# A change to a kernel

A Trainium2 kernel in Tile for eight cores. Each change is traced through the code before it is run; then its result is given, and at the end why.

## The inputs

From the reference program:

~~~python
kernel_name = 'mk_seq_postln_d1_jaxref_r8_1ad984'
~~~

The reference program's inputs, by name, type and shape, before any split over the cores:

~~~text
L0_attn_x: bfloat16 [8, 512, 256]
L0_attn_Wq: bfloat16 [256, 256]
L0_attn_Wk: bfloat16 [64, 256]
L0_attn_Wv: bfloat16 [64, 256]
L0_attn_Wo: bfloat16 [256, 256]
L0_ffn_w_gate: bfloat16 [256, 1024]
L0_ffn_w_up: bfloat16 [256, 1024]
L0_ffn_w_down: bfloat16 [1024, 256]
~~~

## The kernel

This version passes the check below.

~~~python
import numpy as np
import ml_dtypes
import concourse.bass as bass
import concourse.tile as tile
from concourse import mybir
BF = mybir.dt.bfloat16
F32 = mybir.dt.float32
A = mybir.AluOpType
F = mybir.ActivationFunctionType
SCALE = 8.0 ** -0.5
EPS = 1e-5
S, D, H, G = 512, 256, 32, 8
SETS = [(0, 0), (0, 1), (0, 2), (1, 0), (1, 1), (1, 2), (2, 0), (2, 1)]
BLOCKS = [(0, 128), (128, 128), (256, 128), (384, 128)]
def input_shard_spec():
    return {"L0_attn_x": (("core_a", "core_b", "hbm"), None, None)}
def _consts():
    ident = np.eye(128, dtype=np.float32)
    pq = np.zeros((128, 256), np.float32)
    for i in range(3):
        for r in range(4):
            for d in range(8):
                rho, col = 32 * i + 8 * r + d, 32 * r + 8 * i + d
                pq[rho, col] = 1.0
                e, sgn = (d - 4, 1.0) if d >= 4 else (d + 4, -1.0)
                pq[32 * i + 8 * r + e, 128 + col] = sgn
    pkv = np.zeros((128, 192), np.float32)
    for g in range(G):
        for d in range(8):
            c = 8 * g + d
            pkv[c, c] = 1.0
            e, sgn = (d - 4, 1.0) if d >= 4 else (d + 4, -1.0)
            pkv[8 * g + e, 64 + c] = sgn
            pkv[64 + c, 128 + c] = 1.0
    sel = np.zeros((128, 8, 128), np.float32)
    ones = np.zeros((128, 24), np.float32)
    par_of = (np.arange(128) // 32) % 2
    ones[:, 16] = par_of == 0
    ones[:, 17] = par_of == 1
    for s, (t, i) in enumerate(SETS):
        for r in range(4):
            for d in range(8):
                sel[8 * s + d, s, 32 * r + 8 * i + d] = 1.0
                sel[64 + 8 * s + d, s, 32 * r + 8 * i + d] = 1.0
            ones[32 * r + 24 + i, 2 * s + r % 2] = 1.0
            ones[32 * r + 27 + i, 2 * s + r % 2] = 1.0
    inv = 1.0 / 10000.0 ** (np.arange(0, 8, 2, dtype=np.float32) / 8)
    fr = np.einsum("i,j->ij", np.arange(S, dtype=np.float32), inv.astype(np.float32))
    emb = np.concatenate([fr, fr], -1)
    cos = np.tile(np.cos(emb).T, (16, 1))
    sin = np.tile(np.sin(emb).T, (16, 1))
    kcs = np.concatenate([cos[:64], sin[64:]], 0)
    return ident, pq, pkv, ones, cos, sin, kcs, sel
def kernel(tc, ins, outs):
    nc = tc.nc
    out = outs[0]
    x = ins["L0_attn_x"]
    ident, pq, pkv, ones, cos, sin, kcs, sel = _consts()
    bf = ml_dtypes.bfloat16
    cat = lambda *ps: np.ascontiguousarray(np.concatenate(ps, 1))
    c_a = nc.inline_tensor(cat(ident, pkv).astype(bf), name="c_a")
    c_b = nc.inline_tensor(cat(kcs).astype(bf), name="c_b")
    c_c = nc.inline_tensor(cat(pq, cos[:, :128], sin[:, :128], sel[:, 0, :]).astype(bf), name="c_c")
    c_d = nc.inline_tensor(cat(cos[:, 128:], sin[:, 128:]).astype(bf), name="c_d")
    c_e = nc.inline_tensor(np.ascontiguousarray(sel[:, 1:].reshape(128, 896)).astype(bf), name="c_e")
    c_f = nc.inline_tensor(np.ascontiguousarray(ones), name="c_f")
    import contextlib
    with contextlib.ExitStack() as es:
        cp = es.enter_context(tc.tile_pool(name="const", bufs=1))
        wp = es.enter_context(tc.tile_pool(name="work", bufs=2))
        pp = es.enter_context(tc.tile_pool(name="probs", bufs=4))
        psS = es.enter_context(tc.tile_pool(name="psS", bufs=2, space=bass.MemoryType.PSUM))
        psM = es.enter_context(tc.tile_pool(name="psM", bufs=2, space=bass.MemoryType.PSUM))
        psF = es.enter_context(tc.tile_pool(name="psF", bufs=1, space=bass.MemoryType.PSUM))
        es.enter_context(tc.manual_schedule(engines={mybir.EngineType.PE, mybir.EngineType.Activation, mybir.EngineType.DVE, mybir.EngineType.Pool}))
        ca = cp.tile([128, 320], BF, name="ca")
        kcst = cp.tile([128, S], BF, name="kcst")
        cc_ = cp.tile([128, 640], BF, name="cc_")
        trig = cp.tile([128, 2, 384], BF, name="trig")
        selt = cp.tile([128, 7, 128], BF, name="selt")
        onesf = cp.tile([128, 24], F32, name="onesf")
        xs = cp.tile([128, 4, D], BF, name="xs")
        wq = cp.tile([96, 3, D], BF, name="wq")
        wkv = cp.tile([128, D], BF, name="wkv")
        wo = cp.tile([128, 2, D], BF, name="wo")
        wg = cp.tile([128, 2, 1024], BF, name="wg")
        wu = cp.tile([128, 2, 1024], BF, name="wu")
        wd = cp.tile([128, 2, 4, D], BF, name="wd")
        xv = x[0, :, :].rearrange("(t p) d -> p t d", p=128)
        nc.scalar.dma_start(out=ca[:], in_=c_a[:, :])
        nc.sync.dma_start(out=wkv[:64, :], in_=ins["L0_attn_Wk"][:, :])
        nc.sync.dma_start(out=wkv[64:, :], in_=ins["L0_attn_Wv"][:, :])
        nc.scalar.dma_start(out=xs[:, 0:2, :], in_=xv[:, 0:2, :])
        nc.sync.dma_start(out=xs[:, 2:4, :], in_=xv[:, 2:4, :])
        nc.scalar.dma_start(out=kcst[:], in_=c_b[:, :])
        nc.sync.dma_start(out=wq[:, 0:2, :], in_=ins["L0_attn_Wq"][0:192, :].rearrange("(t p) d -> p t d", p=96))
        nc.sync.dma_start(out=cc_[:], in_=c_c[:, :])
        nc.sync.dma_start(out=onesf[:], in_=c_f[:, :])
        nc.sync.dma_start(out=wq[:64, 2, :], in_=ins["L0_attn_Wq"][192:256, :])
        nc.sync.dma_start(out=selt[:], in_=c_e[:, :].rearrange("p (a s) -> p a s", a=7))
        nc.sync.dma_start(out=trig[:], in_=c_d[:, :].rearrange("p (a s) -> p a s", a=2))
        nc.sync.dma_start(out=wo[:], in_=ins["L0_attn_Wo"][:, :].rearrange("(t p) d -> p t d", p=128))
        nc.sync.dma_start(out=wg[:], in_=ins["L0_ffn_w_gate"][:, :].rearrange("(t p) i -> p t i", p=128))
        nc.sync.dma_start(out=wu[:], in_=ins["L0_ffn_w_up"][:, :].rearrange("(t p) i -> p t i", p=128))
        nc.sync.dma_start(out=wd[:], in_=ins["L0_ffn_w_down"][:, :].rearrange("(h j r) n -> j h r n", h=2, r=4))
        idt = ca[:, 0:128]
        pkvt = ca[:, 128:320]
        pqt = cc_[:, 0:256]
        trig0 = cc_[:, 256:512].rearrange("p (a s) -> p a s", a=2)
        sel0 = cc_[:, 512:640]
        zero = cp.tile([128, 512], BF, name="zero")
        nc.vector.memset(zero[:], 0.0)
        mhalf = cp.tile([128, 1], F32, name="mhalf")
        nc.gpsimd.memset(mhalf[:], -0.5)
        xT = cp.tile([128, 2, S], BF, name="xT")
        wqT = cp.tile([128, 3, 2, 256], BF, name="wqT")
        wkvT = cp.tile([128, 2, 192], BF, name="wkvT")
        woT = cp.tile([128, 2, D], BF, name="woT")
        QT = cp.tile([128, 3, S], BF, name="QT")
        KR = cp.tile([128, S], BF, name="KR")
        KF = cp.tile([128, 8, S], BF, name="KF")
        KP = [[cp.tile([128, S], BF, name="KP%d_%d" % (i, j)) for j in range(2)] for i in range(8)]
        V = cp.tile([128, 4, G, 9], BF, name="V")
        nc.gpsimd.memset(V[:, :, :, 8:9], 1.0)
        work = [0.0]
        def mm(o_, l_, r_, start, stop):
            nc.tensor.matmul(o_, l_, r_, start=start, stop=stop)
            n = 1
            for k in r_.shape[1:]:
                n *= k
            work[0] += n * l_.shape[0] / 128.0
        def tr(o_, i_, id_):
            nc.tensor.transpose(o_, i_, id_)
            work[0] += i_.shape[1] * i_.shape[0] / 128.0
        def warm(dst, n):
            nc.tensor.matmul(dst, zero[:, 0:128], zero[:, 0:n], start=True, stop=True)
            work[0] += n
        du = psF.tile([128, 512], F32, name="du", tag="u")
        for _ in range(6):
            warm(du[:], 512)
        pkw = psF.tile([128, 2, 192], F32, name="pkw", tag="g")
        for kt in range(2):
            mm(pkw[:, kt, :], wkv[:, kt * 128:(kt + 1) * 128], pkvt, True, True)
        nc.vector.tensor_copy(wkvT[:], pkw[:])
        pt = [psM.tile([128, 2, 256], BF, name="ptx", tag="om") for _ in range(2)]
        for hf in range(2):
            for tt in range(2):
                for kt in range(2):
                    tr(pt[hf][:, kt, tt * 128:(tt + 1) * 128], xs[:, 2 * hf + tt, kt * 128:(kt + 1) * 128], idt)
        nc.vector.tensor_copy(xT[:, :, 0:256], pt[0][:])
        nc.scalar.copy(xT[:, :, 256:512], pt[1][:])
        scA = psS.tile([128, 1024], F32, name="sc")
        scB = psS.tile([128, 1024], F32, name="sc")
        def wq_t(t, dst):
            n = 96 if t < 2 else 64
            for kt in range(2):
                mm(dst[:, kt * 256:(kt + 1) * 256], wq[:n, t, kt * 128:(kt + 1) * 128], pqt[:n, :], True, True)
        def q_mm(t, c0, cn, da, dr):
            for o_, lo in ((da, 0), (dr, 128)):
                for kt in range(2):
                    mm(o_, wqT[:, t, kt, lo:lo + 128], xT[:, kt, c0:c0 + cn], kt == 0, kt == 1)
        def q_rope(dst, pa, pr, shape, cos_, sin_):
            ta = wp.tile([128, 384], BF, name="ta")
            tb = wp.tile([128, 384], BF, name="tb")
            n = 1
            for k in shape:
                n *= k
            va, vb = ta[:, 0:n], tb[:, 0:n]
            if len(shape) == 2:
                va, vb = (v.rearrange("p (t q) -> p t q", t=shape[0]) for v in (va, vb))
            nc.vector.tensor_tensor(va, pa, cos_, op=A.mult)
            nc.vector.tensor_tensor(vb, pr, sin_, op=A.mult)
            nc.vector.tensor_tensor(dst, va, vb, op=A.add)
        pka = psF.tile([128, 512], F32, name="pka", tag="g")
        for hf in range(2):
            for kt in range(2):
                mm(pka[:, hf * 256:(hf + 1) * 256], wkvT[:, kt, 0:128], xT[:, kt, hf * 256:(hf + 1) * 256], kt == 0, kt == 1)
        for hf in range(2):
            cs = slice(hf * 256, (hf + 1) * 256)
            nc.vector.tensor_tensor(KR[:, cs], pka[:, cs], kcst[:, cs], op=A.mult)
        wq_t(0, scA[:, 0:512])
        nc.scalar.copy(wqT[:, 0].rearrange("p k c -> p (k c)"), scA[:, 0:512])
        pk = psF.tile([128, 512], F32, name="pk", tag="u")
        mm(pk[:], sel0, KR[:], True, True)
        q_mm(0, 0, 128, scB[:, 0:128], scB[:, 128:256])
        nc.scalar.activation(KP[0][0][:], pk[:], F.Identity, scale=onesf[:, 16:17], bias=onesf[:, 0:1])
        q_rope(QT[:, 0, 0:128], scB[:, 0:128], scB[:, 128:256], (128,), trig0[:, 0, :], trig0[:, 1, :])
        nc.vector.tensor_scalar(KP[0][1][:], pk[:], onesf[:, 17:18], onesf[:, 1:2], op0=A.mult, op1=A.add)
        def setup_rest():
            def kp_set(s, tag, engs):
                pk = (psM if tag == "om" else psF).tile([128, 512], F32, name="pk", tag=tag)
                mm(pk[:], selt[:, s - 1, :], KR[:], True, True)
                nc.vector.tensor_copy(KF[:, s, :], pk[:])
                for par in range(2):
                    engs[par].tensor_scalar(KP[s][par][:], KF[:, s, :], onesf[:, 16 + par:17 + par], onesf[:, 2 * s + par:2 * s + par + 1], op0=A.mult, op1=A.add)
            kp_set(1, "g", (nc.vector, nc.vector))
            pv = psM.tile([128, 4, 64], F32, name="pv", tag="om")
            for kt in range(4):
                for k2 in range(2):
                    mm(pv[:, kt, :], xT[:, k2, kt * 128:(kt + 1) * 128], wkvT[:, k2, 128:192], k2 == 0, k2 == 1)
            nc.vector.tensor_copy(V[:, :, :, 0:8], pv[:].rearrange("p k (g d) -> p k g d", g=G))
            yield
            kp_set(2, "u", (nc.vector, nc.gpsimd))
            yield
            for t in (1, 2):
                pw = psF.tile([128, 512], F32, name="pwq", tag="gu"[t - 1])
                wq_t(t, pw)
                nc.vector.tensor_copy(wqT[:, t].rearrange("p k c -> p (k c)"), pw[:])
            yield
            pa = psF.tile([128, 2, 128], F32, name="pa", tag="g")
            pr = psF.tile([128, 2, 128], F32, name="pr", tag="u")
            for t in (1, 2):
                q_mm(t, 0, 128, pa[:, t - 1, :], pr[:, t - 1, :])
            q_rope(QT[:, 1:3, 0:128], pa[:], pr[:], (2, 128), *(trig0[:, k:k + 1, :].to_broadcast([128, 2, 128]) for k in range(2)))
            yield
            tag = ["g", "u"]
            def rest_q(t):
                pa = psF.tile([128, 384], F32, name="pa", tag="g")
                pr = psF.tile([128, 384], F32, name="pr", tag="u")
                q_mm(t, 128, 384, pa[:], pr[:])
                q_rope(QT[:, t, 128:512], pa[:], pr[:], (384,), trig[:, 0, :], trig[:, 1, :])
            for step in (3, "q0", 4, "q1", 5, 6, "q2", 7):
                if isinstance(step, int):
                    kp_set(step, "om", (nc.gpsimd, nc.gpsimd))
                else:
                    rest_q(int(step[1]))
                yield
            pt = psM.tile([128, 2, D], BF, name="pto", tag="om")
            for kt in range(2):
                for ot in range(2):
                    tr(pt[:, kt, ot * 128:(ot + 1) * 128], wo[:, ot, kt * 128:(kt + 1) * 128], idt)
            nc.vector.tensor_copy(woT[:], pt[:])
        def scores_exp(b0, bn, heads, pad):
            nh = len(heads)
            sc = psS.tile([128, 1024], F32, name="sc")
            scv = sc[:].rearrange("p (h k q) -> p h k q", h=nh, k=4)
            half = nh // 2
            if pad > 0:
                warm(sc[:, 0:pad], pad)
            for kt in range(4):
                for j in range(half):
                    for jj in (j, j + half):
                        s, r = divmod(heads[jj], 4)
                        p = 64 * (r // 2)
                        mm(scv[:, jj, kt, :], KP[s][r % 2][p:p + 64, kt * 128:(kt + 1) * 128],
                           QT[p:p + 64, SETS[s][0], b0:b0 + bn], True, True)
            pr = pp.tile([128, 1024], BF, name="pr")
            nc.scalar.activation(pr[:], sc[:], F.Exp, scale=SCALE)
            return pr[:].rearrange("p (h k q) -> p h k q", h=nh, k=4)
        def av(o, pr, heads, bn):
            for j, h in enumerate(heads):
                for kt in range(4):
                    mm(o[:bn, h, :], pr[:, j, kt, :], V[:, kt, h // 4, :], kt == 0, kt == 3)
        def layernorm(dst, y, bn):
            st = wp.tile([128, 6], F32, name="st")
            mv = wp.tile([128, 2], F32, name="mv")
            ve = wp.tile([128, 1], F32, name="ve")
            rs = wp.tile([128, 1], F32, name="rs")
            nc.vector.bn_stats(st[:bn, :], y)
            nc.vector.bn_aggr(mv[:bn, :], st[:bn, :])
            nc.vector.tensor_scalar(ve[:bn, :], mv[:bn, 1:2], EPS, None, op0=A.add)
            nc.gpsimd.tensor_tensor(rs[:bn, :], ve[:bn, :], mhalf[:bn, :], op=A.pow)
            nc.vector.tensor_scalar(dst, y, mv[:bn, 0:1], rs[:bn, :], op0=A.subtract, op1=A.mult)
        def post(bi, o):
            b0, bn = BLOCKS[bi]
            last = bi == len(BLOCKS) - 1
            def gap(n=1):
                if not last:
                    for _ in range(n):
                        yield
            rd = wp.tile([128, H], F32, name="rd")
            on = wp.tile([128, H, 8], BF, name="on")
            nc.vector.reciprocal(rd[:bn, :], o[:bn, :, 8])
            nc.vector.tensor_tensor(on[:bn], o[:bn, :, 0:8], rd[:bn, :].unsqueeze(2).to_broadcast([bn, H, 8]), op=A.mult)
            yield from gap(2)
            onf = on[:].rearrange("p h d -> p (h d)")
            pt = psM.tile([128, 2, 128], BF, name="pt2", tag="om")
            for kt in range(2):
                tr(pt[:, kt, :bn], onf[:bn, kt * 128:(kt + 1) * 128], idt[:bn, :bn])
            oT = wp.tile([128, 2, 128], BF, name="oT")
            nc.vector.tensor_copy(oT[:, :, :bn], pt[:, :, :bn])
            yield from gap()
            pw = psM.tile([128, D], F32, name="pwo", tag="om")
            for kt in range(2):
                mm(pw[:bn, :], oT[:, kt, :bn], woT[:, kt, :], kt == 0, kt == 1)
            y = wp.tile([128, D], F32, name="y")
            tt, p0 = divmod(b0, 128)
            nc.vector.tensor_tensor(y[:bn, :], pw[:bn, :], xs[p0:p0 + bn, tt, :], op=A.add)
            x1 = wp.tile([128, D], BF, name="x1", bufs=3)
            layernorm(x1[:bn, :], y[:bn, :], bn)
            yield from gap(3)
            pt = psM.tile([128, 2, 128], BF, name="pt3", tag="om")
            for kt in range(2):
                tr(pt[:, kt, :bn], x1[:bn, kt * 128:(kt + 1) * 128], idt[:bn, :bn])
            x1T = wp.tile([128, 2, 128], BF, name="x1T")
            nc.vector.tensor_copy(x1T[:, :, :bn], pt[:, :, :bn])
            yield from gap()
            hs = []
            def up_half(pool_tile, w, hf, r0):
                for r in (r0, r0 + 1):
                    for kt in range(2):
                        mm(pool_tile[:, r, :bn], w[:, kt, bass.ds(hf * 512 + r, 128, step=4)], x1T[:, kt, :bn], kt == 0, kt == 1)
            for hf in range(2):
                pg = psF.tile([128, 4, 128], F32, name="pg", tag="g")
                up_half(pg, wg, hf, 0)
                yield from gap()
                up_half(pg, wg, hf, 2)
                yield from gap()
                th = wp.tile([128, 4, 128], F32, name="th")
                nc.scalar.activation(th[:, :, :bn], pg[:, :, :bn], F.Tanh, scale=0.5)
                pu = psF.tile([128, 4, 128], F32, name="pu", tag="u")
                up_half(pu, wu, hf, 0)
                yield from gap()
                up_half(pu, wu, hf, 2)
                g1 = wp.tile([128, 4, 128], F32, name="g1")
                h = wp.tile([128, 4, 128], F32, name="h")
                nc.vector.scalar_tensor_tensor(g1[:, :, :bn], th[:, :, :bn], 1.0, pg[:, :, :bn], op0=A.add, op1=A.mult)
                nc.vector.tensor_tensor(h[:, :, :bn], g1[:, :, :bn], pu[:, :, :bn], op=A.mult)
                yield from gap()
                a = wp.tile([128, 4, 128], F32, name="a")
                nc.vector.tensor_scalar(a[:, :, :bn].bitcast(mybir.dt.int32), h[:, :, :bn].bitcast(mybir.dt.int32), 0x7FFFFFFF, None, op0=A.bitwise_and)
                mx = wp.tile([128, 2, 128], F32, name="mx")
                mn = wp.tile([128, 2, 128], F32, name="mn")
                av_ = a[:].rearrange("p (u v) q -> p u v q", v=2)
                nc.vector.tensor_tensor(mx[:, :, :bn], av_[:, :, 0, :bn], av_[:, :, 1, :bn], op=A.max)
                nc.vector.tensor_tensor(mn[:, :, :bn], av_[:, :, 0, :bn], av_[:, :, 1, :bn], op=A.min)
                lo = wp.tile([128, 128], F32, name="lo")
                hi = wp.tile([128, 128], F32, name="hi")
                th2 = wp.tile([128, 128], F32, name="th2")
                nc.vector.tensor_tensor(lo[:, :bn], mx[:, 0, :bn], mx[:, 1, :bn], op=A.min)
                nc.vector.tensor_tensor(hi[:, :bn], mn[:, 0, :bn], mn[:, 1, :bn], op=A.max)
                nc.vector.tensor_tensor(th2[:, :bn], lo[:, :bn], hi[:, :bn], op=A.max)
                mk = wp.tile([128, 4, 128], BF, name="mk")
                nc.vector.tensor_tensor(mk[:, :, :bn], a[:, :, :bn], th2[:, :bn].unsqueeze(1).to_broadcast([128, 4, bn]), op=A.is_ge)
                hh = wp.tile([128, 4, 128], BF, name="hh", tag="hh", bufs=3)
                nc.gpsimd.tensor_tensor(hh[:, :, :bn], mk[:, :, :bn], h[:, :, :bn], op=A.mult)
                hs.append(hh)
            yield from gap(4)
            pd = psF.tile([128, D], F32, name="pd", tag="g")
            for hf in range(2):
                for r in range(4):
                    mm(pd[:bn, :], hs[hf][:, r, :bn], wd[:, hf, r, :], hf == 0 and r == 0, hf == 1 and r == 3)
                    if r % 2:
                        yield from gap()
            y2 = wp.tile([128, D], F32, name="y2")
            nc.vector.scalar_tensor_tensor(y2[:bn, :], pd[:bn, :], 0.5, x1[:bn, :], op0=A.mult, op1=A.add)
            ob = wp.tile([128, D], BF, name="ob", tag="ob%d" % bi, bufs=1)
            every = cp.tile([128, 8, D], BF, name="every%d" % bi)
            layernorm(ob[:bn, :], y2[:bn, :], bn)
            with tc.collective(replica_groups=[list(range(8))], shared_outs=[every[:]], sems=1) as cc:
                (recv,) = cc.sems
                cc.remote_dma_broadcast_einops(every[:], ob[:], remote_sem=recv, repeat="R p f -> S p R f")
                cc.wait_inc(recv, 16, acquire=[every[:]])
            nc.sync.dma_start(out=out[:, b0:b0 + bn, :].rearrange("r p f -> p r f"), in_=every[:bn])
            yield
        chunks = []
        for bi, (b0, bn) in enumerate(BLOCKS):
            if bn == 128:
                hl = [[4 * s + par, 4 * s + par + 2] for s in range(8) for par in range(2)]
            else:
                hl = [[4 * s + r for r in range(4)] for s in range(8)]
            for heads in hl:
                chunks.append((bi, b0, bn, heads, heads is hl[-1]))
        LAG = 2
        os_, prs = {}, {}
        active = [setup_rest()]
        def advance():
            for g in list(active):
                if next(g, "end") == "end":
                    active.remove(g)
        def do_av(c):
            bi, b0, bn, heads, last = chunks[c]
            if bi not in os_:
                os_[bi] = psM.tile([128, H, 9], F32, name="o", tag="om")
            av(os_[bi], prs.pop(c), heads, bn)
            if last:
                active.append(post(bi, os_[bi]))
        for c, (bi, b0, bn, heads, last) in enumerate(chunks):
            pad = 0 if c == 0 else int(min(512, max(0, 1200 - work[0])))
            work[0] = 0.0
            prs[c] = scores_exp(b0, bn, heads, pad)
            if c >= LAG:
                do_av(c - LAG)
            advance()
        for c in range(len(chunks) - LAG, len(chunks)):
            do_av(c)
        while active:
            advance()
~~~

## The check

Each version is built for the chip and then run in the instruction-level simulator with its race detector on. The run must end, and the outputs must be finite and agree with the reference within bounds. A version can fail by a data race, a semaphore race, a deadlock, NaN or inf, wrong values, a read of memory that it has not written, or a refusal by the build. The simulator fills memory that was never written with NaN and refuses most reads of bytes that still belong to an earlier tile. Tile gives a tile its slot at its first write; tiles of one tag take their slots in the order in which the code first writes them, while other ready work may be reordered; a deadlock over slots is found when the kernel is built. The race detector takes semaphore waits and drains, with what follows from them, as order. Queue order serves between TensorE's matmuls and transposes, except in the row-tile case below; on another engine it does not order a compute instruction's write after an earlier compute instruction's read, whatever the distance. It also counts as data races, when nothing orders them, two engines on one PSUM bank and 32-partition quadrant, reads included; two matmuls from different row tiles of one tiling mode into one bank and quadrant; and two Pool instructions in which different Q7 cores both read or both write the same 16 partitions, the cores being counted from each operand's start partition. A wait on an engine's compute instruction covers its earlier compute instructions. Most reads of SBUF or PSUM bytes last written under another tensor's name are refused, padding included.

## Change 1, to the kernel above

~~~diff
--- before.py
+++ after.py
@@ -180,11 +180,15 @@
             nc.vector.tensor_tensor(KR[:, cs], pka[:, cs], kcst[:, cs], op=A.mult)
         wq_t(0, scA[:, 0:512])
         nc.scalar.copy(wqT[:, 0].rearrange("p k c -> p (k c)"), scA[:, 0:512])
+        wq_t(1, scA[:, 512:1024])
+        nc.scalar.copy(wqT[:, 1].rearrange("p k c -> p (k c)"), scA[:, 512:1024])
         pk = psF.tile([128, 512], F32, name="pk", tag="u")
         mm(pk[:], sel0, KR[:], True, True)
         q_mm(0, 0, 128, scB[:, 0:128], scB[:, 128:256])
+        wq_t(2, scB[:, 512:1024])
         nc.scalar.activation(KP[0][0][:], pk[:], F.Identity, scale=onesf[:, 16:17], bias=onesf[:, 0:1])
         q_rope(QT[:, 0, 0:128], scB[:, 0:128], scB[:, 128:256], (128,), trig0[:, 0, :], trig0[:, 1, :])
+        nc.scalar.copy(wqT[:, 2].rearrange("p k c -> p (k c)"), scB[:, 512:1024])
         nc.vector.tensor_scalar(KP[0][1][:], pk[:], onesf[:, 17:18], onesf[:, 1:2], op0=A.mult, op1=A.add)
         def setup_rest():
             def kp_set(s, tag, engs):
@@ -193,19 +197,16 @@
                 nc.vector.tensor_copy(KF[:, s, :], pk[:])
                 for par in range(2):
                     engs[par].tensor_scalar(KP[s][par][:], KF[:, s, :], onesf[:, 16 + par:17 + par], onesf[:, 2 * s + par:2 * s + par + 1], op0=A.mult, op1=A.add)
-            kp_set(1, "g", (nc.vector, nc.vector))
+            kp_set(1, "u", (nc.vector, nc.vector))
             pv = psM.tile([128, 4, 64], F32, name="pv", tag="om")
             for kt in range(4):
                 for k2 in range(2):
                     mm(pv[:, kt, :], xT[:, k2, kt * 128:(kt + 1) * 128], wkvT[:, k2, 128:192], k2 == 0, k2 == 1)
             nc.vector.tensor_copy(V[:, :, :, 0:8], pv[:].rearrange("p k (g d) -> p k g d", g=G))
             yield
-            kp_set(2, "u", (nc.vector, nc.gpsimd))
-            yield
-            for t in (1, 2):
-                pw = psF.tile([128, 512], F32, name="pwq", tag="gu"[t - 1])
-                wq_t(t, pw)
-                nc.vector.tensor_copy(wqT[:, t].rearrange("p k c -> p (k c)"), pw[:])
+            kp_set(2, "om", (nc.vector, nc.gpsimd))
+            yield
+            kp_set(3, "om", (nc.gpsimd, nc.gpsimd))
             yield
             pa = psF.tile([128, 2, 128], F32, name="pa", tag="g")
             pr = psF.tile([128, 2, 128], F32, name="pr", tag="u")
@@ -219,7 +220,7 @@
                 pr = psF.tile([128, 384], F32, name="pr", tag="u")
                 q_mm(t, 128, 384, pa[:], pr[:])
                 q_rope(QT[:, t, 128:512], pa[:], pr[:], (384,), trig[:, 0, :], trig[:, 1, :])
-            for step in (3, "q0", 4, "q1", 5, 6, "q2", 7):
+            for step in (4, 5, "q0", 6, "q1", 7, "q2"):
                 if isinstance(step, int):
                     kp_set(step, "om", (nc.gpsimd, nc.gpsimd))
                 else:
@@ -261,18 +262,18 @@
             nc.vector.tensor_scalar(ve[:bn, :], mv[:bn, 1:2], EPS, None, op0=A.add)
             nc.gpsimd.tensor_tensor(rs[:bn, :], ve[:bn, :], mhalf[:bn, :], op=A.pow)
             nc.vector.tensor_scalar(dst, y, mv[:bn, 0:1], rs[:bn, :], op0=A.subtract, op1=A.mult)
+        ffn_done = [0]
         def post(bi, o):
             b0, bn = BLOCKS[bi]
             last = bi == len(BLOCKS) - 1
             def gap(n=1):
-                if not last:
-                    for _ in range(n):
-                        yield
+                for _ in range(n):
+                    yield
             rd = wp.tile([128, H], F32, name="rd")
             on = wp.tile([128, H, 8], BF, name="on")
             nc.vector.reciprocal(rd[:bn, :], o[:bn, :, 8])
             nc.vector.tensor_tensor(on[:bn], o[:bn, :, 0:8], rd[:bn, :].unsqueeze(2).to_broadcast([bn, H, 8]), op=A.mult)
-            yield from gap(2)
+            yield from gap(3)
             onf = on[:].rearrange("p h d -> p (h d)")
             pt = psM.tile([128, 2, 128], BF, name="pt2", tag="om")
             for kt in range(2):
@@ -300,6 +301,8 @@
                 for r in (r0, r0 + 1):
                     for kt in range(2):
                         mm(pool_tile[:, r, :bn], w[:, kt, bass.ds(hf * 512 + r, 128, step=4)], x1T[:, kt, :bn], kt == 0, kt == 1)
+            while ffn_done[0] < bi:
+                yield
             for hf in range(2):
                 pg = psF.tile([128, 4, 128], F32, name="pg", tag="g")
                 up_half(pg, wg, hf, 0)
@@ -342,6 +345,7 @@
                     mm(pd[:bn, :], hs[hf][:, r, :bn], wd[:, hf, r, :], hf == 0 and r == 0, hf == 1 and r == 3)
                     if r % 2:
                         yield from gap()
+            ffn_done[0] += 1
             y2 = wp.tile([128, D], F32, name="y2")
             nc.vector.scalar_tensor_tensor(y2[:bn, :], pd[:bn, :], 0.5, x1[:bn, :], op0=A.mult, op1=A.add)
             ob = wp.tile([128, D], BF, name="ob", tag="ob%d" % bi, bufs=1)
@@ -365,7 +369,7 @@
         os_, prs = {}, {}
         active = [setup_rest()]
         def advance():
-            for g in list(active):
+            for g in reversed(list(active)):
                 if next(g, "end") == "end":
                     active.remove(g)
         def do_av(c):
~~~

### Trace

1. The hunks, in order.
 a. Prologue: `wq_t(1, scA[:, 512:1024])` and `wq_t(2, scB[:, 512:1024])` fill the second banks of the two "sc" tiles. Two new `nc.scalar.copy` write `wqT[:, 1]` and `wqT[:, 2]`.
 b. `setup_rest`: set 1 moves from tag "g" to "u", set 2 from "u" to "om", set 3 moves earlier. The "pwq" tiles go.
 c. The step list becomes (4, 5, "q0", 6, "q1", 7, "q2").
 d. `ffn_done` is added. `gap` now yields for the last block too, and the first gap is 3 instead of 2.
 e. `while ffn_done[0] < bi: yield` stands before the FFN, and the increment after the `pd` matmuls.
 f. `advance` walks `active` backwards.

2. Shapes and operands of (a). `scA` is 1024 fp32, 4096 bytes, so columns 512:1024 are exactly bank 1 of the tile. `wq_t` writes two 256-column slices, each `True, True`. The second one's start clears written bits of the first, not its data, and nothing accumulates there. For t=1 the contraction has 96 rows, for t=2 64; `wq[:64, 2, :]` is loaded by its own DMA, and rows 64 to 95 of that slice stay unread. ScalarE may read PSUM and write bf16 to SBUF. Each copied source is 512 columns, all written.

3. Do the engines meet in one bank? ACT copies bank 0 of `scA` while PE writes bank 1. PE writes bank 1 of `scB` while DVE may read bank 0 in `q_rope`, and ACT later copies bank 1 during those reads. The Trainium skill's PSUM page makes a collision a matter of bank and quadrant, and these banks differ. `pk` is read by ACT and by DVE; Tile tracks same-bank pairs of engines, and their code order is the old one.

4. Does `wq_t(2)` bring a row-tile conflict? It has K=64 at partition 0, into bank 1 of `scB`. Score chunks put jj=0 (p=0) in bank 0 and jj=1 (p=64) in bank 1, also K=64. So a later chunk in that slot writes bank 1 from the other row tile, where queue order would not serve. However, that chunk is a new tile. Its first write needs the release of `scB`, which includes the ACT copy `wqT[:, 2] <- scB[:, 512:1024]`. That copy waits for the `wq_t(2)` matmuls, so their completion comes before the chunk through a semaphore chain.

5. In-order cycles in the prologue? PE: wq_t(0), wq_t(1), pk, q_mm, wq_t(2). ACT: copy 0, copy 1, KP[0][0], copy 2. DVE: KR, rope, KP[0][1]. q_mm needs copy 0, which needs only wq_t(0); copy 2 needs wq_t(2), whose predecessors need KR and copy 0. Every arrow points back in code order. Chunk 0's "sc" needs the release of `scA`, all of whose readers are already issued.

6. Producers before consumers. `scores_exp` at c comes before `advance` at c, and chunk c of block 0 uses KP[c//2]. Advances: c=0 set 1 and V; c=1 set 2; c=2 set 3; c=3 QT tiles 1 and 2 for block 0; c=4 set 4; c=5 set 5; c=6 q0; c=7 set 6; c=8 q1; c=9 set 7; c=10 q2; c=11 woT.
 Needs: set 1 at 2, set 2 at 4, set 3 and QT tile 1 at 6, set 4 at 8, set 5 at 10, set 6 and QT tile 2 at 12, set 7 at 14, q0 at 16, q1 at 22, q2 at 28, V at 2, woT at 21. Every one is met. `wqT[:, 1:3]` is written in the prologue, before c=3.

7. Tags "g", "u" and "om" during setup. Set 1's `pk` in "u" follows the first `pk`, whose two readers are issued earlier. At c=3, `pa` takes "g" from `pka`, whose KR multiplies are issued. "om" runs pv, pk2, o0 (c=2), pk3, sets 4 to 7, pto. o0 holds one of two slots through c=17; each other tile is written and read within one generator step, so the second slot turns over.

8. Post timing. Yields before the FFN: 3+1+3+1=8. FFN: 4 per half, so 8, then 4, then 4 in the `pd` loop.
 post(0) starts at c=17, FFN at 25, increment at 41.
 post(1) starts at 33 and tests at 41. The backward walk visits it before post(0), so it sees 0 and yields; its FFN runs 42 to 58.
 post(2) starts at 49, tests at 57 and 58, and its FFN runs 59 to 75.
 post(3) starts at round 64, after the tail `do_av`, tests from 72, and its FFN starts at 76. The predecessor always remains in `active` until it increments, so the Python loop ends.

9. Could post(1)'s `pg` be written while `pd` in "g" still awaits its reader later in code? `ffn_done[0] += 1` precedes `y2`, but no yield lies between them. `y2` is therefore issued before post(1) next runs, and the order stands.

10. Slots in posts. o1 is first written at c=18, after o0's reads at 17; o2 at 34 after 33; o3 at 50 after 49. pt2, pwo and pt3 are each consumed within a step.
 x1 (3 slots) is written at 21, 37, 53, 68 and last read at 41, 58, 75 and at the end: at most two live. x1T (2 slots) is written at 24, 40, 56, 71 and its reads end by about 32, 49, 66: no third is live. `hh` (3 slots): post(0)'s pair is consumed by 41, and post(1)'s first comes at 46. `h` crosses one yield only, and FFNs never overlap.
 Every reused slot has its readers earlier in code, so the slot order contains no cycle.

11. Collectives: each block keeps its own `every`, `ob` and semaphore, and the blocks' order is the same on all cores. Spreading the last post adds no wait on a peer. The Pool operations keep their operands and start partitions.

12. Weighing. No fault followed from the lines. The riskiest new access is `wq_t(2)` into `scB` bank 1, later written from another row tile; the `scB[:, 512:1024]` copy and the slot release close it. The second is the FFN serialisation, closed by the lack of a yield before `y2`. The forecast is that this version passes.

Verdict before the run: it passes the check (chance of passing: 88 in 100).

### Result

The version passed the check.

## Why change 1 passed

A near version deadlocked:

~~~text
concourse.bass_interp.DeadlockException: Deadlock detected!
Tile pg_1968 (needed by I-1969, InstMatmult from kernel.py::127) is waiting for a slot of tag 'g' of pool 'psF' (bufs=1); all of that tag's slots are held by pg_1868.
If the tiles on a line above must be live at the same time, raise bufs= for their tag or give some of them another tag.
Core 0, ins I-1970, InstMatmult from kernel.py::127 deadlocked waiting for instruction I-1969, InstMatmult from kernel.py::127 to start in instruction I-1970
Core 0, ins I-1971, InstMatmult from kernel.py::127 deadlocked waiting for instruction I-1970, InstMatmult from kernel.py::127 to start in instruction I-1971
[cut]
~~~

From that version to this one:

~~~diff
--- before.py
+++ after.py
@@ -263,11 +263,11 @@
             nc.gpsimd.tensor_tensor(rs[:bn, :], ve[:bn, :], mhalf[:bn, :], op=A.pow)
             nc.vector.tensor_scalar(dst, y, mv[:bn, 0:1], rs[:bn, :], op0=A.subtract, op1=A.mult)
+        ffn_done = [0]
         def post(bi, o):
             b0, bn = BLOCKS[bi]
             last = bi == len(BLOCKS) - 1
             def gap(n=1):
-                if not last:
-                    for _ in range(n):
-                        yield
+                for _ in range(n):
+                    yield
             rd = wp.tile([128, H], F32, name="rd")
             on = wp.tile([128, H, 8], BF, name="on")
@@ -302,4 +302,6 @@
                     for kt in range(2):
                         mm(pool_tile[:, r, :bn], w[:, kt, bass.ds(hf * 512 + r, 128, step=4)], x1T[:, kt, :bn], kt == 0, kt == 1)
+            while ffn_done[0] < bi:
+                yield
             for hf in range(2):
                 pg = psF.tile([128, 4, 128], F32, name="pg", tag="g")
@@ -344,4 +346,5 @@
                     if r % 2:
                         yield from gap()
+            ffn_done[0] += 1
             y2 = wp.tile([128, D], F32, name="y2")
             nc.vector.scalar_tensor_tensor(y2[:bn, :], pd[:bn, :], 0.5, x1[:bn, :], op0=A.mult, op1=A.add)
~~~

The place most easily broken is psF tag "g", which has `bufs=1`. Both `pg` and `pd` of every post use it, on in-order engines.

In the near version `gap` yields nothing for the last block. post(3) starts in round 64 and, walked first by `reversed`, issues its whole FFN at once. post(2) began its FFN at 57. By round 63 it had filled its second `pg` and half of `pu`; its `g1`, the last reader of `pg`, comes later in round 64.

So post(3)'s `pg` waits for the slot. The slot waits for post(2)'s `g1`, which stands on DVE behind post(3)'s `g1`, and that needs post(3)'s `pg`. The message prints one `pg` waiting for tag 'g' held by another and names no block, but the rounds leave only this pair. The first `pg` of post(1) and of post(2), in rounds 41 and 57, follows a `pd`, and each second `pg` follows its own post's `g1` in code. So pg_1868 is post(2)'s and pg_1968 post(3)'s.

`while ffn_done[0] < bi: yield` with `ffn_done[0] += 1` prevents this: FFNs start at 25, 42, 59 and 76, each after its predecessor's `y2` is issued. Yielding gaps alone would put post(3)'s `pg` in round 72 ahead of post(2)'s last `pd` matmuls on PE, a likely cycle too (not run).

The rule, that in-order work must not need a slot released only by work behind it, comes from the code and the message.

On a chip. No chip run of this version is shown, and a pass in the simulator leaves that open.

The trace in hindsight. Step 8 decided it: the recounted FFN starts 25, 42, 59 and 76 and the increments at 41, 58 and 75 hold. Step 10 draws the right conclusion, "FFNs never overlap".

Step 12 is incomplete in "closed by the lack of a yield before `y2`". That answers step 9's question, since it places `y2` before the next `pg` in code; what keeps the FFNs apart is the `while ffn_done[0] < bi` loop. Step 12 also ranks `scB` bank 1 above the FFN order, yet the near version's deadlock lay in the FFN order. The other counts, including the chunk needs and the x1, x1T and `hh` rounds, agree with the code.

The pass settles the prologue's bank and row-tile doubts for the simulator only.

To carry over. When generators that share a `bufs=1` PSUM tag are interleaved on in-order engines, and the walking order or the yields change, tabulate the rounds in which each holds the tag. Check that the tile's last reader is not queued behind work that needs the same slot.
